# Wout preparation: split in natural layout and transposed by DMA instead of by TensorE through PSUM

A Trainium2 kernel in raw Bass, reviewed for correctness before it was run.

## The reference

~~~python
import numpy as np
import jax
import jax.numpy as jnp
def _softmax(x, axis=-1):
    return jax.nn.softmax(x, axis=axis)
def _gelu(x):
    return jax.nn.gelu(x, approximate=True)
def _silu(x):
    return jax.nn.silu(x)
def _sigmoid(x):
    return jax.nn.sigmoid(x)
def _layernorm(x, axis=-1, eps=1e-05):
    m = jnp.mean(x, axis=axis, keepdims=True)
    v = jnp.var(x, axis=axis, keepdims=True)
    return (x - m) / jnp.sqrt(v + eps)
def _scatter_add(tgt, idx, src, axis=0):
    return tgt.at[idx].add(src)
def _segment_sum(src, seg, n):
    return jax.ops.segment_sum(src, seg, n)
kernel_name = 'mk_xattn_ffn_d1_seqx_r2_ae0200'
def setup_inputs(seed: int=0):
    np.random.seed(seed)
    _w = jnp.asarray
    def _rec_inputs():
        import jax
        import jax.numpy as jnp
        _rk = jax.random.key(seed)
        x = 7.22e-05 + 1 * jax.random.normal(jax.random.fold_in(_rk, 1), (8, 1024, 1024), jnp.float32)
        _lenS = 1024 - jax.random.randint(jax.random.fold_in(_rk, 7), (8,), 0, max(1, 1024 // 4) + 1, jnp.int32)
        _lenS2 = 64 - jax.random.randint(jax.random.fold_in(_rk, 8), (8,), 0, max(1, 64 // 4) + 1, jnp.int32)
        _ctx_512P = jax.random.normal(jax.random.fold_in(_rk, 11), (8, 16, 256), jnp.float32)
        _ctx_512c = jax.random.dirichlet(jax.random.fold_in(_rk, 511), 0.3 * jnp.ones((16,), jnp.float32), (8, 64))
        _ctx_512t = jnp.einsum('bsk,bkd->bsd', _ctx_512c, _ctx_512P)
        _ctx_512t = _ctx_512t * jax.lax.rsqrt(jnp.mean(jnp.square(_ctx_512t)) + 1e-12) * 0.953939
        ctx_512 = -0.000514642 + 1.00011 * (_ctx_512t + 0.3 * jax.random.normal(jax.random.fold_in(_rk, 611), (8, 64, 256), jnp.float32))
        return (x, ctx_512)
    x, ctx_512 = _rec_inputs()
    def _L0_xattn_setup():
        import jax, jax.numpy as jnp
        import numpy as np
        B, S, H, NH, L = (2, 1024, 1024, 16, 256)
        HD = H // NH
        key = jax.random.key(seed)
        k1, k2, k3, k4, k5 = jax.random.split(key, 5)
        scale = 0.02
        return {'q': jax.random.normal(k1, (B, S, H), dtype=jnp.float32), 'latent_kv': jax.random.normal(k2, (B, S, L), dtype=jnp.float32), 'Wq': jax.random.normal(k3, (H, H), dtype=jnp.float32) * scale, 'Wkv_expand': jax.random.normal(k4, (2 * H, L), dtype=jnp.float32) * scale, 'Wout': jax.random.normal(k5, (H, H), dtype=jnp.float32) * scale}
    _L0_xattn_all = _L0_xattn_setup()
    _L0_xattn_in = {k: v for k, v in _L0_xattn_all.items() if k in ('Wq', 'Wkv_expand', 'Wout')}
    del _L0_xattn_all
    def _L0_ffn_setup():
        import jax, jax.numpy as jnp
        import numpy as np
        E4M3_MAX = 448.0
        def _quant_e4m3(t):
            amax = jnp.max(jnp.abs(t)).astype(jnp.float32)
            scale = jnp.maximum(amax / E4M3_MAX, 1e-12)
            fp8 = (t.astype(jnp.float32) / scale).astype(jnp.float8_e4m3fn)
            return (fp8, scale)
        def _scaled_mm(a_fp8, b_fp8, sa, sb):
            acc = jnp.matmul(a_fp8.astype(jnp.float32), b_fp8.astype(jnp.float32))
            return (acc * (sa * sb)).astype(jnp.bfloat16)
        key = jax.random.key(seed)
        k1, k2 = jax.random.split(key)
        x = jax.random.normal(k1, (4, 1024, 1024), dtype=jnp.bfloat16)
        weight = (jax.random.normal(k2, (1024, 1024), dtype=jnp.bfloat16) * 0.02).astype(jnp.bfloat16)
        return {'x': x, 'weight': weight}
    _L0_ffn_all = _L0_ffn_setup()
    _L0_ffn_in = {k: v for k, v in _L0_ffn_all.items() if k in ('weight',)}
    del _L0_ffn_all
    return {'x': x, 'ctx_512': ctx_512, 'L0_xattn_Wq': _L0_xattn_in['Wq'], 'L0_xattn_Wkv_expand': _L0_xattn_in['Wkv_expand'], 'L0_xattn_Wout': _L0_xattn_in['Wout'], 'L0_ffn_weight': _L0_ffn_in['weight']}
def reference(x, ctx_512, L0_xattn_Wq, L0_xattn_Wkv_expand, L0_xattn_Wout, L0_ffn_weight):
    import jax
    import jax.numpy as jnp
    def _L0_xattn_ref(q, latent_kv, Wq, Wkv_expand, Wout):
        import jax, jax.numpy as jnp
        import numpy as np
        B, S, H, NH, L = (2, 1024, 1024, 16, 256)
        HD = H // NH
        b, sq, _ = q.shape
        sk = latent_kv.shape[1]
        qp = q @ Wq.T
        kv = latent_kv @ Wkv_expand.T
        k, v = jnp.split(kv, 2, axis=-1)
        qh = qp.reshape(b, sq, NH, HD).transpose(0, 2, 1, 3)
        kh = k.reshape(b, sk, NH, HD).transpose(0, 2, 1, 3)
        vh = v.reshape(b, sk, NH, HD).transpose(0, 2, 1, 3)
        inv_sqrt_d = 1.0 / jnp.sqrt(jnp.float32(HD))
        scores = jnp.einsum('bhqd,bhkd->bhqk', qh, kh) * inv_sqrt_d
        causal = jnp.tril(jnp.ones((sq, sk), dtype=bool))
        scores = jnp.where(causal, scores, jnp.finfo(scores.dtype).min)
        attn = jax.nn.softmax(scores, axis=-1)
        out = jnp.einsum('bhqk,bhkd->bhqd', attn, vh)
        out = out.transpose(0, 2, 1, 3).reshape(b, sq, H)
        return out @ Wout.T
    def _L0_ffn_ref(x, weight):
        import jax, jax.numpy as jnp
        import numpy as np
        E4M3_MAX = 448.0
        def _quant_e4m3(t):
            amax = jnp.max(jnp.abs(t)).astype(jnp.float32)
            scale = jnp.maximum(amax / E4M3_MAX, 1e-12)
            fp8 = (t.astype(jnp.float32) / scale).astype(jnp.float8_e4m3fn)
            return (fp8, scale)
        def _scaled_mm(a_fp8, b_fp8, sa, sb):
            acc = jnp.matmul(a_fp8.astype(jnp.float32), b_fp8.astype(jnp.float32))
            return (acc * (sa * sb)).astype(jnp.bfloat16)
        w_fp8, w_scale = _quant_e4m3(weight)
        x2d = x.reshape(-1, x.shape[-1])
        x_fp8, x_scale = _quant_e4m3(x2d)
        out2d = _scaled_mm(x_fp8, w_fp8.T, x_scale, w_scale)
        return out2d.reshape(*x.shape[:-1], out2d.shape[-1])
    x = x + _L0_xattn_ref(_layernorm(x, axis=-1), ctx_512, L0_xattn_Wq, L0_xattn_Wkv_expand, L0_xattn_Wout)
    x = x + _L0_ffn_ref(_layernorm(x, axis=-1), L0_ffn_weight)
    return x
_drawn_inputs = setup_inputs
def setup_inputs(seed=0):
    import zlib
    import numpy as np
    out = dict(_drawn_inputs(seed))
    spreads = {}
    factors = {'L0_xattn_Wq': 4.578}
    for name, (base, spread) in spreads.items():
        noise = np.random.default_rng([zlib.crc32(name.encode()), seed]).standard_normal(out[name].shape)
        drawn = base * np.exp(spread * noise) if base else spread * noise
        out[name] = jnp.asarray(drawn.astype(out[name].dtype))
    for name, factor in factors.items():
        out[name] = (out[name] * factor).astype(out[name].dtype)
    return out
~~~

## The kernel before

This version passed the check below.

Parts that the change does not touch are left out, as marked.

~~~python
from contextlib import ExitStack
import concourse.bass as bass
from concourse import mybir
F32 = mybir.dt.float32
F16 = mybir.dt.float16
BF16 = mybir.dt.bfloat16
U32 = mybir.dt.uint32
ALU = mybir.AluOpType
ACT = mybir.ActivationFunctionType
AX = mybir.AxisListType
ROWS_MAX = bass.bass_isa.ReduceOp.max
P = 128
HD = 64
LN_EPS = 1e-5
E4M3_MAX = 448.0
AMAX_TO = 2.0 ** 13
M_SCALE = 2.0 ** -20
N_SCALE = 2.0 ** -14
XN_SCALE = 2.0 ** 10
P_SCALE = 2.0 ** 14
KV_TO = 2.0 ** 14
AMAX_FLOOR = 2.0 ** -40
ROUND_SHIFT = 2.0 ** 20
ROUND_UNDER = 2.0 ** 20 - 4.0
ROUND_UNDER = 2.0 ** 20 - 4.0
ROUND_LEAST = 1.5 * 2.0 ** 14
EXPONENT_BITS = 0x7F800000
HALF_BIT = 0x00400000
MASKED = -3.0e38
def xattn_ffn_kernel(nc, x, ctx, Wq, Wkv, Wout, Wffn, out):
    B, S, H = x.shape
    SK, L = ctx.shape[1:]
    NH = H // HD
    NP = NH // 2
    CT = H // P
    LT = L // P
    TB = S // P
    T = B * TB
    KEYS = B * SK
    HALF = 512
    REST = SK - 1
    RH = NH // 2 * REST
# ... lines 43 to 45 left out
    with ExitStack() as scope:
        def sb(name, shape, dt):
            return scope.enter_context(nc.sbuf_tensor(name, shape, dt))
        def sem(name):
            return scope.enter_context(nc.semaphore(name))
        x1_dram = nc.dram_tensor("x1_scratch", [T * P, H], F32, kind="Internal").ap()
        kv_dram = nc.dram_tensor("kv_scratch", [2, P, 2 * NP, KEYS], F16, kind="Internal").ap()
# ... lines 53 to 110 left out
        ps_all = scope.enter_context(nc.psum_tensor("ps_all", [P, 4 * H], F32))
        ps_s, ps_o, ps_x, ps_p = (ps_all[:, i * H:(i + 1) * H] for i in range(4))
        def flat(t):
            return t[:].rearrange("p a b c -> p (a b c)")
        wq_f = flat(m_buf).bitcast(F32).rearrange("p (j c) -> p j c", c=H)
        wout_f = flat(n_buf).bitcast(F32).rearrange("p (a c) -> p a c", c=H)
        wkv_f = tile_space[:, 8:12, :].rearrange("p a (b l) -> p (a b) l", l=L)
        ctx_f = tile_space[:, 12, :].rearrange("p (a l) -> p a l", l=L)
        ctx_t, ctx_d = (tile_space[:, i, :].rearrange("p (a k) -> p a k", a=LT) for i in (3, 2))
        wkv_t = wo_t[:, 1].rearrange("p j c -> p (j c)").bitcast(F32).rearrange("p (a q) -> p a q", a=LT)
        w8_flat = w8_raw[:].rearrange("p j c -> p (j c)").bitcast(F16)
        k_split = [w8_flat[:, i:i + 4096].rearrange("p (j k) -> p j k", k=KEYS) for i in (0, 4096)]
        V_SLOTS = (9, 10, 11, 2)
        v_split = [tile_space[:, i, :].bitcast(F16).rearrange("p (s j k) -> p s j k", s=2, k=KEYS) for i in V_SLOTS]
        wq_nat = [wq_stack[:].rearrange("p (j e) c -> p e j c", e=2)[:, s] for s in (0, 1)]
        peak_spread = [tile_space[:, 6, 0:2 * P], tile_space[:, 6, 2 * P:3 * P], tile_space[:, 6, 3 * P:4 * P],
                       tile_space[:, 3, 0:P]]
        PEAK_PS = [ps_p[:, 0:2 * P], ps_s[:, 0:P], ps_o[:, 0:P], ps_o[:, 0:P]]
        unread = [tile_space[:, i, :] for i in (12, 7)]
        NG = 2 * NP
        EVEN, ODD = slice(0, HD), slice(HD, P)
        const_made = sem("const_made")
        got_ctx = sem("got_ctx")
        got_wkv = [sem(f"got_wkv{q}") for q in range(4)]
        got_wq = [sem(f"got_wq{i}") for i in range(4)]
        got_wout = [sem(f"got_wout{i}") for i in range(4)]
        turned = sem("turned")
        turned_read = sem("turned_read")
        ctx_made = sem("ctx_made")
        key0_made = sem("key0_made")
        kv_read = sem("kv_read")
        peak_rows = sem("peak_rows")
        peak_turned = sem("peak_turned")
        peak_read = sem("peak_read")
        wout_sum = sem("wout_sum")
        wkv_sum = sem("wkv_sum")
        wout_hi = sem("wout_hi")
        wout_lo = sem("wout_lo")
        wout_full = sem("wout_full")
        k_stored = sem("k_stored")
        scales_made = sem("scales_made")
        dve_step = sem("dve_step")
        kv_hi = sem("kv_hi")
        wq_hi = sem("wq_hi")
        wq_split = sem("wq_split")
        kv_stored = sem("kv_stored")
        got_k = sem("got_k")
        got_v = sem("got_v")
# ... lines 159 to 230 left out
        LAST_COLS = (slice(0, HALF), slice(HALF, HALF + HALF // 2), slice(HALF + HALF // 2, H))
        LAST_PS = (ps_s, ps_s, ps_o)
# ... lines 233 to 244 left out
            return n if isinstance(n, int) and n < 2 else n + 1 if parity == 0 else n - 1
        y_ps = [ps_all[:, 0:H], ps_all[:, HALF:HALF + H]]
        r_ps = ps_all[:, 3 * HALF:4 * HALF].bitcast(BF16)
        u_ps = [ps_x, ps_p]
        ORDER0 = "soxsoxposxpos"
        SLOTS0 = [(ps_s, ps_o, ps_x, ps_p)["soxp".index(k)] for k in ORDER0]
        EARLIER0 = [max((m for m in range(n) if ORDER0[m] == ORDER0[n]), default=None) for n in range(13)]
        KV_USES = (3, 4, 5, 6, 9, 10, 11, 12)
        PEAKS_AT = 2
        WOUT_PS = [(ps_o, ps_p, ps_x)[i] for i in (0, 1, 2, 0, 1, 2, 1, 0)]
        WOUT_AT = {1: 3, 2: 4, 3: 5, 4: 6, 5: 7}
        FIRST_PAIR_AT, SECOND_PAIR_AT = 6, 8
        def is_step(tt, n):
            return isinstance(tt, int) and tt == n
        QUAD = CT // 2
        grow_ps = [ps_p, ps_x]
        AMAX_AT = {(1, 2): (0, 1), (1, 3): (2, 3), (1, 4): (4, 5), (1, 5): (6, 7)}
        QUANT_AT = {(3 + a // 2, 2 + a % 2 * 2): a for a in range(CT)}
        def uses(b, grown, c):
            return b * CT + grown * QUAD + c // 2
        PASSES = ((0, 0), (0, 1), (1, 0))
# ... lines 266 to 269 left out
        FIRST_PAIRS_AT = {2: 2, 4: 3}
        PAIRS_AT = {0: 1, 5: 2, 8: 3}
        NEXT_PAIR_AT = 2
        KEYS_AT_S = {6: (0, 1)}
        KEYS_AT_O = {2: (2, 3), 5: (4, 5), 8: (6, 7)}
# ... lines 275 to 295 left out
        def _(sp):
# ... lines 297 to 313 left out
            for i in range(4):
                quarter = slice(2 * i, 2 * i + 2)
                sp.dma_start(wout_f[:, quarter, :], wout_rows[:, quarter, :]).then_inc(got_wout[i], 16)
            def load_k(of):
                for s in range(2):
# ... lines 319 to 324 left out
            def turn_p(t, e):
                sp.dma_start_transpose(pt_blocks[e], p_rows2.rearrange("p s n -> p (s n)")).then_inc(p_turned, 16)
            def first_v(g2):
                part = slice(2 * g2, 2 * g2 + 2)
                sp.wait_ge(kv_read, 5 + g2)
                for s in range(2):
                    sp.dma_start(v_rows[:, s, part, :], v_split[g2][:, s, :, 0:SK]).then_inc(got_v, 16)
                for s in range(2):
                    sp.dma_start(kv_dram[s, :, NP + 2 * g2:NP + 2 * g2 + 2, :], v_split[g2][:, s]).then_inc(kv_stored, 16)
            sp.wait_ge(x_lo, 1)
            turn_x(0, 0)
            load_x(xa, got_xa, 2, 0)
            sp.wait_ge(kv_read, 4)
            for s, src in enumerate(k_split):
                sp.dma_start(kv_dram[s, :, 0:NP, :], src).then_inc(k_stored, 16)
            for g2 in range(4):
                first_v(g2)
            sp.wait_ge(x_lo, 2)
            turn_x(1, 1)
            load_x(xa, got_xa, 3, 1)
            sp.wait_ge(kv_stored, 128)
            load_x(xr, got_xr, 0, 0)
            sp.wait_ge(p_lo, 1)
            turn_p(0, 0)
            def next_k(b):
                sp.wait_ge(grow_full[1], uses(b - 1, 0, CT - 1) + 1)
                load_k(lambda s: kv_dram[s, :, 0:NP, bass.ds(b * SK, SK)])
            def next_v(b):
                sp.wait_ge(grow_full[1], uses(b - 1, 1, CT - 1) + 1)
                load_v(lambda s: kv_dram[s, :, NP:NG, bass.ds(b * SK, SK)])
            def load_w8(half):
                part = slice(4 * half, 4 * half + 4)
# ... lines 357 to 456 left out
        def _(pe):
# ... lines 458 to 470 left out
            for lt in range(LT):
                for a in range(KEYS // P):
                    mm = nc.tensor.transpose(to[:, (lt * 4 + a) * P:(lt * 4 + a + 1) * P],
                                             ctx_f[:, a, lt * P:(lt + 1) * P], ident[:])
            mm.then_inc(turned, 1)
            def turn_wkv(q):
                pe.wait_ge(got_wkv[q], 16)
                to = next_slot()
                for lt in range(LT):
                    for a in range(4):
                        mm = nc.tensor.transpose(to[:, (lt * 4 + a) * P:(lt * 4 + a + 1) * P],
                                                 wkv_f[:, 4 * q + a, lt * P:(lt + 1) * P], ident[:])
                mm.then_inc(turned, 1)
            def expand(g2):
                if g2 == 0:
# ... lines 486 to 488 left out
                for half in range(2):
                    g = 2 * g2 + half
                    for lt in range(LT):
                        mm = nc.tensor.matmul(to[:, half * HALF:(half + 1) * HALF],
                                              wkv_t[:, lt, g * P:(g + 1) * P], of[:, lt, :],
                                              start=(lt == 0), stop=(lt == LT - 1))
                mm.then_inc(turned, 1)
            def turn_peaks(i):
                pe.wait_ge(peak_rows, i + 1)
                for k in range(2 if i == 0 else 1):
                    mm = nc.tensor.transpose(PEAK_PS[i][:, k * P:(k + 1) * P], peak_spread[i][:, k * P:(k + 1) * P], ident[:])
                mm.then_inc(peak_turned, 1)
            turn_wkv(0)
            turn_wkv(1)
            turn_peaks(0)
            pe.wait_ge(turned_read, 3)
            for g2 in range(3):
                expand(g2)
            pe.wait_ge(peak_read, 1)
            expand(3)
            pe.wait_ge(kv_read, 1)
            turn_peaks(1)
            turn_wkv(2)
            pe.wait_ge(peak_read, 2)
            turn_wkv(3)
            pe.wait_ge(turned_read, 4)
# ... lines 515 to 517 left out
            expand(5)
            pe.wait_ge(peak_read, 3)
            expand(6)
            expand(7)
            def make_m(ct, n, keys=lambda s, j: k_rows[:, s, j, :]):
                to = grow_ps[ct % 2]
                if not is_step(n, 0):
                    pe.wait_ge(grow_free[ct % 2], n)
                for j in range(NP):
                    for i, (ws, ks) in enumerate(PASSES):
                        for k, rows in enumerate((EVEN, ODD)):
                            h = 2 * j + k
                            mm = nc.tensor.matmul(to[:, place(h) * SK:(place(h) + 1) * SK],
                                                  wq_nat[ws][rows, j, ct * P:(ct + 1) * P], keys(ks, j)[rows],
                                                  start=(i == 0), stop=(i == len(PASSES) - 1))
                mm.then_inc(grow_full[ct % 2], 1)
            def first_m(ct):
                make_m(ct, ct // 2, lambda s, j: k_split[s][:, j, 0:SK])
            WOUT_FREE = ((peak_read, 4), (grow_free[0], 4), (grow_free[1], 4), (wout_lo, 1), (wout_lo, 2),
                         (wout_lo, 3), (wout_lo, 5), (wout_lo, 4))
            def turn_wout(j):
                pe.wait_ge(got_wout[3], 16)
                pe.wait_ge(*WOUT_FREE[j])
                for a in range(CT):
                    mm = nc.tensor.transpose(WOUT_PS[j][:, a * P:(a + 1) * P], wout_f[:, a, j * P:(j + 1) * P], ident[:])
                mm.then_inc(wout_full, 1)
            def make_n_pair(b, m):
                if is_step(b, 0):
                    pe.wait_ge(wout_lo, (7, 7, 7, 8)[m])
                for k in range(2):
                    pe.wait_ge(grow_free[k], uses(b, 1, 2 * m + k))
                for i, (vs, ws) in enumerate(PASSES):
                    for half in range(2):
                        cols = slice(half * HALF, (half + 1) * HALF)
                        for q, j in enumerate((2 * m, 2 * m + 1)):
                            keys = (EVEN, ODD)[q]
                            for k, rows in enumerate((EVEN, ODD)):
                                mm = nc.tensor.matmul(grow_ps[k][keys, cols], v_rows[rows, vs, j, :],
                                                      wo_t[rows, ws, j, cols],
                                                      start=(i == 0), stop=(i == len(PASSES) - 1))
                                if i == len(PASSES) - 1 and half == 1 and q == 1:
                                    mm.then_inc(grow_full[k], 1)
            def scores(left, weave=lambda c: None, ready=lambda c: None):
                for c in range(CT):
# ... lines 562 to 569 left out
                    if c == CT - 1:
                        mm.then_inc(s_full, 1)
                    weave(c + 1)
            def split_product(to, left, right, full, weave=lambda c: None, ready=lambda c: None, block=lambda c: c):
                for c in range(CT):
# ... lines 575 to 582 left out
                    if c == CT - 1:
                        mm.then_inc(full, 1)
                    weave(c + 1)
            def turn(to, tile, full, by=ident):
                for c in range(CT):
                    mm = nc.tensor.transpose(to[:, c * P:(c + 1) * P], tile[:, c * P:(c + 1) * P], by[:])
                mm.then_inc(full, 1)
            def turn_w8(a):
                pe.wait_ge(w8_ready, a + 1)
# ... lines 592 to 599 left out
            def step(b, tt, e, t):
# ... lines 601 to 605 left out
                if not known or t + 1 < T:
# ... lines 607 to 611 left out
                        pe.wait_ge(got_k, 32 * b + 32)
                        if b == 2:
                            pe.wait_ge(w_scale_made, 1)
                        if b >= 3:
                            pe.wait_ge(w8_ready, 2 * (b - 2))
                    def between(c):
                        if n_here and t != 0 and c in PAIRS_AT:
                            make_n_pair(b, PAIRS_AT[c])
                        if known and t == 0:
                            if c in WOUT_AT:
                                turn_wout(WOUT_AT[c])
                            if c == FIRST_PAIR_AT:
                                make_n_pair(0, 0)
                            if c == SECOND_PAIR_AT:
                                make_n_pair(0, 1)
                        if m_next:
                            for k in KEYS_AT_S.get(c, ()):
                                make_m(k, uses(b + 1, 0, k))
                    def m_chunk(c):
                        if m_last:
                            pe.wait_ge(grow_free[c % 2], uses(b + 1, 0, c) + 1)
                    between(0)
                    scores(xt_buf[1 - e], between, m_chunk)
                if last and 1 <= tt <= W8_EARLY:
                    turn_w8(tt - 1)
                if b == 2 and is_step(tt, 5):
                    pe.wait_ge(w_amax_rows, 1)
                    nc.tensor.transpose(ps_x[:, 0:P], w_spread, ident[:]).then_inc(w_amax_turned, 1)
                if known and t == T - 1:
                    pe.wait_ge(last_p_ready, 2)
# ... lines 642 to 649 left out
                elif known and t == T - 1:
                    for k, cols in enumerate(LAST_COLS):
                        if k == 2:
                            pe.wait_ge(x1_ready, t + 1)
                        for c in range(CT):
                            for i, (ls, rs) in enumerate(PASSES):
                                mm = nc.tensor.matmul(LAST_PS[k][:, cols], pt_buf[e][:, ls, c * P:(c + 1) * P],
                                                      n_buf[:, rs, c, cols], start=(c == 0 and i == 0),
                                                      stop=(c == CT - 1 and i == len(PASSES) - 1))
                        mm.then_inc((o_part, o_part, o_full)[k], 1)
                elif known and t == T - 2:
                    def last_p(c):
                        if c in (6, 7):
                            turn_last_p(c - 6)
                    split_product(ps_o, pt_buf[e], n_buf, o_full, last_p)
                else:
                    def n_chunk(c):
                        if n_here:
                            pe.wait_ge(grow_free[c % 2], uses(b, 1, c) + 1)
                    if known and t == 0:
                        pe.wait_ge(wout_lo, CT)
                    def next_n(c):
                        if known and t == 0 and c in FIRST_PAIRS_AT:
                            make_n_pair(0, FIRST_PAIRS_AT[c])
                        if is_step(tt, TB - 1) and c == NEXT_PAIR_AT:
                            pe.wait_ge(got_v, 32 * b + 160)
                            make_n_pair(b + 1, 0)
                    split_product(ps_o, pt_buf[e], n_buf, o_full, next_n, n_chunk, n_block)
            pe.wait_ge(wq_split, 4)
            pe.wait_ge(kv_read, 6)
            for c in range(2):
                first_m(c)
            pe.wait_ge(x_turned, 16)
            pe.wait_ge(kv_read, 8)
            def first_chunk(c):
                pe.wait_ge(grow_free[c % 2], c // 2 + 1)
                if c + 2 < CT:
                    first_m(c + 2)
                if c == PEAKS_AT:
                    turn_peaks(3)
            scores(xt_buf[0], ready=first_chunk)
            for j in range(3):
                turn_wout(j)
            for b in range(B):
                batch(pe, b, step, unroll=(b == B - 1))
            for a in range(W8_EARLY, CT):
                turn_w8(a)
            def turn_r(count, m, buf, first=False):
                pe.wait_ge(r_ready, count)
                if not first:
                    pe.wait_ge(rt_ready, m)
                turn(r_ps, r_t[buf], r_full, ident_bf)
            def linear(t, e, left, between=None):
                for k in range(2):
# ... lines 704 to 712 left out
                    if k == 0 and is_step(t, T - 1):
                        mm.then_inc(y_half, 1)
                    if k == 0 and between is not None:
                        between()
                mm.then_inc(y_full, 1)
            def linear_pair(q, i, last=False):
                t = q * 8 + 2 * i
# ... lines 720 to 725 left out
            pe.wait_ge(x_amax_rows, 1)
            nc.tensor.transpose(ps_o[:, 0:P], spread, ident[:]).then_inc(x_amax_turned, 1)
            pe.wait_ge(w8_read, CT)
            pe.wait_ge(x1_ready, T + 1)
# ... lines 730 to 742 left out
        def _(act):
            def copy_out(n, to):
                act.wait_ge(turned, n + 1)
                nc.scalar.activation(to, SLOTS0[n][:].rearrange("p (a k) -> p a k", a=2),
                                     ACT.Copy).then_inc(turned_read, 1)
            def split_wq_hi(i):
                pairs = slice(2 * i, 2 * i + 2)
                nc.scalar.activation(wq_nat[0][:, pairs, :], wq_f[:, pairs, :], ACT.Copy,
                                     scale=to_f16[:, 0:1]).then_inc(wq_hi, 1)
            def copy_wkv(n, q):
                copy_out(n, wkv_t[:, :, q * HALF:(q + 1) * HALF])
            def split_kv_hi(n, to, col):
                act.wait_ge(turned, n + 1)
                nc.scalar.activation(to, SLOTS0[n][:].rearrange("p (a k) -> p a k", a=2),
                                     ACT.Copy, scale=to_f16[:, col:col + 1]).then_inc(kv_hi, 1)
            def split_k_hi(g2):
                split_kv_hi(3 + g2, k_split[0][:, 2 * g2:2 * g2 + 2, :], 1)
            def split_v_hi(g2):
                split_kv_hi(9 + g2, v_split[g2][:, 0], 3)
            def sum_wout(a):
                act.wait_ge(got_wout[a // 2], 16)
                if a >= 2:
                    act.wait_ge(wout_sum, a - 1)
                nc.scalar.activation(unread[a % 2], wout_f[:, a, :], ACT.Abs, accum_out=peaks[:, a:a + 1]).then_inc(wout_sum, 1)
            def split_wout_hi(j):
                act.wait_ge(wout_full, j + 1)
                nc.scalar.activation(wo_t[:, 0, j, :], WOUT_PS[j][:], ACT.Copy, scale=to_f16[:, 2:3]).then_inc(wout_hi, 1)
            def take_n(c, n):
                act.wait_ge(grow_full[c % 2], n + 1)
                nc.scalar.activation(n_buf[:, 0, n_block(c), :], grow_ps[c % 2][:], ACT.Copy,
                                     scale=N_SCALE).then_inc(grow_hi[c % 2], 1)
            def take_m(c, n):
                act.wait_ge(grow_full[c % 2], n + 1)
                nc.scalar.activation(keys_of(0, c), rest_of(grow_ps[c % 2][:]), ACT.Copy,
                                     scale=M_SCALE).then_inc(grow_hi[c % 2], 1)
            def x_high(t, e):
                act.wait_ge(xn_ready, t + 1)
                if not is_step(t, 0):
                    act.wait_ge(x_turned, 16 * t)
                nc.scalar.activation(x_rows2[:, 0, :], xn[e], ACT.Copy, scale=XN_SCALE).then_inc(x_hi, 1)
            def p_high(t):
                act.wait_ge(p_ready, t + 1)
                if not is_step(t, 0):
                    act.wait_ge(p_turned, 16 * t)
                nc.scalar.activation(p_rows2[:, 0, :], pr, ACT.Copy, scale=P_SCALE).then_inc(p_hi, 1)
            def exponentials(t):
                act.wait_ge(s_read, t + 1)
                nc.scalar.activation(ex, sub, ACT.Exp, scale=score_scale[:]).then_inc(exp_done, 1)
            def deviations(t, e):
                act.wait_ge(mean_ready, t + 1)
                nc.scalar.activation(dev[e], x1[e], ACT.Abs, bias=neg_mean[e][:]).then_inc(dev_ready, 1)
            def quotients(a, t):
                act.wait_ge(w_scale_made, 1)
                act.wait_ge(p_lo, t + 1)
                if a > 0:
                    act.wait_ge(w8_ready, a)
                nc.scalar.activation(sub, w8_raw[:, a, :], ACT.Copy, scale=small[:, 5:6]).then_inc(w_quot, 1)
            def w_magnitudes(a, t):
                act.wait_ge(w_value, a + 1)
                act.wait_ge(p_lo, t + 2)
                nc.scalar.activation(sub, ps_p[:], ACT.Abs, scale=ROUND_UNDER).then_inc(w_magnitude, 1)
            def copy_w8(a):
                act.wait_ge(w8_full, a + 1)
                nc.scalar.activation(w8_t[:, :, a * P:(a + 1) * P], w8_ps[a % 4].rearrange("p (c o) -> p c o", c=CT),
                                     ACT.Copy).then_inc(w8_read, 1)
            def step(b, tt, e, t):
                known = isinstance(t, int)
# ... lines 810 to 857 left out
                if known and t == T - 2:
                    act.wait_ge(last_p_turned, 1)
                    nc.scalar.activation(pt_buf[1 - e][:, 0, :], last_p_ps[0], ACT.Copy).then_inc(last_p_ready, 1)
                if piece is not None:
                    w_magnitudes(piece, t)
# ... lines 863 to 872 left out
            act.wait_ge(got_wkv[2], 16)
            nc.scalar.activation(tile_space[:, 8, :], tile_space[:, 10, :], ACT.Abs, accum_out=peaks[:, 8:9]).then_inc(wkv_sum, 1)
            split_k_hi(2)
            split_k_hi(3)
# ... lines 877 to 887 left out
            split_v_hi(1)
            sum_wout(3)
            split_v_hi(2)
            sum_wout(4)
            split_v_hi(3)
            for c in range(3):
                take_m(c, c // 2)
                sum_wout(5 + c)
            x_high(1, 1)
            for c in range(3, CT):
                take_m(c, c // 2)
            act.wait_ge(scales_made, 4)
            split_wout_hi(0)
            split_wout_hi(1)
            exponentials(0)
            for j in range(2, 6):
                split_wout_hi(j)
            p_high(0)
            split_wout_hi(6)
            split_wout_hi(7)
            for b in range(B):
                batch(act, b, step, unroll=True)
            for a in range(W8_EARLY, CT):
                copy_w8(a)
            def magnitudes(n, j):
                e = j % 2
                t, i = tile_of(n, e), tile_of(j, e) if isinstance(n, int) and n < 2 else j + 1 - 2 * e
                act.wait_ge(got_x1[i], (t - i) * (16 // X2) + 16)
                if not (isinstance(n, int) and n < 2):
                    act.wait_ge(r_ready, n - 1)
                nc.scalar.activation(u_ps[e], x2[i], ACT.Abs, bias=quant_b20[:, bass.ds(t, 1)],
                                     scale=quant_a20[:, bass.ds(t, 1)]).then_inc(u_ready, 1)
            def values(n, j):
                e = j % 2
                t, i = tile_of(n, e), j + 1 - 2 * e
                act.wait_ge(a_done, n - 1)
                nc.scalar.activation(v_t[e], x2[i], ACT.Identity, bias=quant_b[:, bass.ds(t, 1)],
                                     scale=quant_a[:, bass.ds(t, 1)]).then_inc(v_ready, 1)
            def scaled(t, e, first=False):
                act.wait_ge(y_full, t + 1)
                if not first:
                    act.wait_ge(sum_ready, t - 1)
                nc.scalar.activation(y_t[e], y_ps[e], ACT.Copy, scale=small[:, 8:9]).then_inc(y_ready, 1)
            AHEAD = 5
            act.wait_ge(w8_read, CT)
# ... lines 933 to 954 left out
            for k in range(2):
                cols = slice((1 - k) * HALF, (2 - k) * HALF)
                act.wait_ge((y_half, y_full)[k], (1, T)[k])
                nc.scalar.activation(y_t[1][:, cols], y_ps[1][:, cols], ACT.Copy,
                                     scale=small[:, 8:9]).then_inc(y_part, 1)
        @block.vector
        def _(dve):
# ... lines 962 to 966 left out
            def powers(cols, n, to=AMAX_TO):
# ... lines 968 to 970 left out
                then(nc.vector.tensor_scalar(from_f16[:, cols], amax4_all[:, cols], 1.0 / to, None, ALU.mult))
                nc.vector.reciprocal(to_f16[:, cols], from_f16[:, cols]).then_inc(scales_made, 1)
                dve.wait_ge(scales_made, n)
            def wkv_sums(q):
# ... lines 975 to 988 left out
                dve.wait_ge(kv_hi, KV_USES.index(n) + 1)
                nc.vector.scalar_tensor_tensor(out=lo, in0=SLOTS0[n][:].rearrange("p (a k) -> p a k", a=2),
                                               scalar=to_f16[:, col:col + 1], in1=hi, op0=ALU.mult,
                                               op1=ALU.subtract).then_inc(kv_read, 1)
            def split_k_lo(g2):
                part = slice(2 * g2, 2 * g2 + 2)
                split_kv_lo(3 + g2, k_split[1][:, part, :], k_split[0][:, part, :], 1)
            def split_v_lo(g2):
                split_kv_lo(9 + g2, v_split[g2][:, 1], v_split[g2][:, 0], 3)
            def split_wout_lo(j):
                dve.wait_ge(wout_hi, j + 1)
                nc.vector.scalar_tensor_tensor(out=wo_t[:, 1, j, :], in0=WOUT_PS[j][:], scalar=to_f16[:, 2:3],
                                               in1=wo_t[:, 0, j, :], op0=ALU.mult,
                                               op1=ALU.subtract).then_inc(wout_lo, 1)
            def take_n(c, n):
                dve.wait_ge(grow_hi[c % 2], n + 1)
                nc.vector.scalar_tensor_tensor(out=n_buf[:, 1, n_block(c), :], in0=grow_ps[c % 2][:], scalar=N_SCALE,
                                               in1=n_buf[:, 0, n_block(c), :], op0=ALU.mult,
                                               op1=ALU.subtract).then_inc(grow_free[c % 2], 1)
            def take_m(c, n):
                dve.wait_ge(grow_hi[c % 2], n + 1)
                nc.vector.scalar_tensor_tensor(out=keys_of(1, c), in0=rest_of(grow_ps[c % 2][:]), scalar=M_SCALE,
                                               in1=keys_of(0, c), op0=ALU.mult,
                                               op1=ALU.subtract).then_inc(grow_free[c % 2], 1)
            def x_low(t, e):
                dve.wait_ge(x_hi, t + 1)
                nc.vector.scalar_tensor_tensor(out=x_rows2[:, 1, :], in0=xn[e], scalar=XN_SCALE, in1=x_rows2[:, 0, :],
                                               op0=ALU.mult, op1=ALU.subtract).then_inc(x_lo, 1)
            def p_low(t):
                dve.wait_ge(p_hi, t + 1)
                nc.vector.scalar_tensor_tensor(out=p_rows2[:, 1, :], in0=pr, scalar=P_SCALE, in1=p_rows2[:, 0, :],
                                               op0=ALU.mult, op1=ALU.subtract).then_inc(p_lo, 1)
            def variance(t, e):
                dve.wait_ge(got_xa[e], (t - e) * 8 + 16)
# ... lines 1023 to 1029 left out
            def normalise(t, e):
                dve.wait_ge(rstd_ready, t + 1)
                nc.vector.tensor_scalar(xn[e], xa[e], mv_a[e][:, 0:1], rstd[e][:], ALU.subtract,
                                        ALU.mult).then_inc(xn_ready, 1)
            def heads(ap):
                return ap.rearrange("p (h k) -> p h k", h=NH)
            def across(ap):
                return ap.unsqueeze(2).to_broadcast([P, NH, SK])
            def mask_scores(t):
                dve.wait_ge(s_full, t + 1)
                for half in range(2):
                    bank = rest_scores[:, half]
                    mm = nc.vector.tensor_tensor(bank, bank, causal[:, 1:SK].unsqueeze(1).to_broadcast([P, NH // 2, REST]),
                                                 ALU.add)
                mm.then_inc(masked, 1)
            def maxima(t, masks=None):
                if masks is None:
# ... lines 1047 to 1057 left out
            def sums(t):
                dve.wait_ge(exp_done, t + 1)
                nc.vector.tensor_reduce(hsum[:], heads(ex), AX.X, ALU.add).then_inc(sum_done, 1)
            def probabilities(t):
                dve.wait_ge(sum_done, t + 1)
                nc.vector.reciprocal(hinv[:], hsum[:]).then_inc(inv_done, 1)
# ... lines 1064 to 1199 left out
            def all_peaks(i, to):
                dve.wait_ge(peak_turned, i + 1)
                nc.vector.tensor_reduce(to, PEAK_PS[i].rearrange("p (k q) -> p k q", q=P), AX.X,
                                        ALU.max).then_inc(peak_read, 1)
                dve.wait_ge(peak_read, i + 1)
            dve.wait_ge(got_ctx, 16)
            then(nc.vector.tensor_reduce(small[:, 8:9], ctx_f, AX.XY, ALU.max, apply_absolute_value=True))
# ... lines 1207 to 1251 left out
            variance(1, 1)
            take_m(1, 0)
            normalise(1, 1)
            take_m(2, 1)
            dve.wait_ge(wout_sum, CT)
            then(nc.vector.tensor_reduce(small[:, 15:16], peaks[:, 0:8], AX.X, ALU.max))
            spread_peaks(3, small[:, 15:16])
            x_low(1, 1)
            take_m(3, 1)
            take_m(4, 2)
            all_peaks(3, amax4_all[:, 2:3])
            powers(slice(2, 3), 4)
            for c in range(5, CT):
                take_m(c, c // 2)
            then(nc.vector.tensor_scalar(out_scale[:], from_f16[:, 2:3], from_f16[:, 3:4],
                                         1.0 / (N_SCALE * P_SCALE), ALU.mult, ALU.mult))
            nc.vector.memset(wait_carrier[:], 0.0).then_inc(x1_ready, 1)
            dve.wait_ge(kv_stored, 128)
            mask_scores(0)
            maxima(0, masks=1)
            for j in range(3):
                split_wout_lo(j)
            sums(0)
            split_wout_lo(3)
            split_wout_lo(4)
            probabilities(0)
            split_wout_lo(5)
            p_low(0)
            split_wout_lo(6)
            split_wout_lo(7)
            for b in range(B):
                batch(dve, b, step, unroll=True)
            edge = small[:, 8:14]
            dve.wait_ge(got_xr[1], (T - 2) * 8 + 16)
            dve.wait_ge(x1_stored[1], (T - 2) * 8)
            for n, cols in enumerate(LAST_COLS):
                dve.wait_ge((o_part, o_part, o_full)[n], (1, 2, T)[n])
                nc.vector.scalar_tensor_tensor(out=x1[1][:, cols], in0=LAST_PS[n][:, cols], scalar=out_scale[:],
                                               in1=xr[1][:, cols], op0=ALU.mult,
                                               op1=ALU.add).then_inc((end_step, end_step, x1_ready)[n], 1)
# ... lines 1292 to 1321 left out
            then(nc.vector.scalar_tensor_tensor(out=quant_b[:], in0=mean1[:], scalar=-1.0, in1=quant_a[:], op0=ALU.mult,
                                                op1=ALU.mult))
            nc.vector.tensor_scalar(quant_a20, quant_a[:], ROUND_UNDER, None, ALU.mult).then_inc(quant_ready, 1)
            nc.vector.tensor_scalar(quant_b20, quant_b[:], ROUND_UNDER, None, ALU.mult).then_inc(quant_ready, 1)
            nc.vector.tensor_scalar(small[:, 8:9], small[:, 6:7], small[:, 4:5], None, ALU.mult).then_inc(quant_ready, 1)
            def first_values(t):
                dve.wait_ge(got_x1[t], 16)
# ... lines 1329 to 1385 left out
_INS = ['x', 'ctx_512', 'L0_xattn_Wq', 'L0_xattn_Wkv_expand', 'L0_xattn_Wout', 'L0_ffn_weight']
_OUTS = [((8, 1024, 1024), 'float32')]
def kernel(**inputs):
# ... lines 1389 to 1394 left out
    for name in _INS:
        a = _np.ascontiguousarray(inputs[name])
        arrays[f"in_{name}_dram"] = a
        args.append(nc.dram_tensor(f"in_{name}_dram", a.shape, _mybir.dt.from_np(a.dtype), kind="ExternalInput").ap())
    for i, (shape, dtype) in enumerate(_OUTS):
        dt = _mybir.dt.from_np(_np.dtype(dtype))
        args.append(nc.dram_tensor(f"out_{i}_dram", shape, dt, kind="ExternalOutput").ap())
# ... lines 1402 to 1405 left out
~~~

## The change

The change takes the eight turns of Wout, each of eight 128x128-block transposes, off TensorE and out of PSUM. Each row block of Wout is scaled and split into an f16 high and low half in its natural layout, ScalarE writing the high half and VectorE the low half. SP then turns each [128, 2048] block with one DMA transpose straight into `wo_t`. Three blocks are staged in tile slots 6, 7 and 12, and the other five go over Wout rows already consumed, so no extra SBUF is needed and the second tile's scores are no longer interleaved with Wout turns.

~~~diff
--- before.py
+++ after.py
@@ -122,12 +122,15 @@
         k_split = [w8_flat[:, i:i + 4096].rearrange("p (j k) -> p j k", k=KEYS) for i in (0, 4096)]
         V_SLOTS = (9, 10, 11, 2)
         v_split = [tile_space[:, i, :].bitcast(F16).rearrange("p (s j k) -> p s j k", s=2, k=KEYS) for i in V_SLOTS]
         wq_nat = [wq_stack[:].rearrange("p (j e) c -> p e j c", e=2)[:, s] for s in (0, 1)]
+        wout_split = [tile_space[:, i, :].bitcast(F16) for i in (6, 7, 12)] + [
+            flat(n_buf)[:, a * 2048:(a + 1) * 2048] for a in range(CT - 3)]
         peak_spread = [tile_space[:, 6, 0:2 * P], tile_space[:, 6, 2 * P:3 * P], tile_space[:, 6, 3 * P:4 * P],
                        tile_space[:, 3, 0:P]]
         PEAK_PS = [ps_p[:, 0:2 * P], ps_s[:, 0:P], ps_o[:, 0:P], ps_o[:, 0:P]]
         unread = [tile_space[:, i, :] for i in (12, 7)]
+        wo_blocks = wo_t[:].rearrange("p s j c -> p (s j) c")
         NG = 2 * NP
         EVEN, ODD = slice(0, HD), slice(HD, P)
         const_made = sem("const_made")
         got_ctx = sem("got_ctx")
@@ -145,9 +148,9 @@
         wout_sum = sem("wout_sum")
         wkv_sum = sem("wkv_sum")
         wout_hi = sem("wout_hi")
         wout_lo = sem("wout_lo")
-        wout_full = sem("wout_full")
+        wout_turned = sem("wout_turned")
         k_stored = sem("k_stored")
         scales_made = sem("scales_made")
         dve_step = sem("dve_step")
         kv_hi = sem("kv_hi")
@@ -250,11 +253,9 @@
         SLOTS0 = [(ps_s, ps_o, ps_x, ps_p)["soxp".index(k)] for k in ORDER0]
         EARLIER0 = [max((m for m in range(n) if ORDER0[m] == ORDER0[n]), default=None) for n in range(13)]
         KV_USES = (3, 4, 5, 6, 9, 10, 11, 12)
         PEAKS_AT = 2
-        WOUT_PS = [(ps_o, ps_p, ps_x)[i] for i in (0, 1, 2, 0, 1, 2, 1, 0)]
-        WOUT_AT = {1: 3, 2: 4, 3: 5, 4: 6, 5: 7}
-        FIRST_PAIR_AT, SECOND_PAIR_AT = 6, 8
+        FIRST_PAIR_AT, SECOND_PAIR_AT = 7, 8
         def is_step(tt, n):
             return isinstance(tt, int) and tt == n
         QUAD = CT // 2
         grow_ps = [ps_p, ps_x]
@@ -330,8 +331,11 @@
                 for s in range(2):
                     sp.dma_start(v_rows[:, s, part, :], v_split[g2][:, s, :, 0:SK]).then_inc(got_v, 16)
                 for s in range(2):
                     sp.dma_start(kv_dram[s, :, NP + 2 * g2:NP + 2 * g2 + 2, :], v_split[g2][:, s]).then_inc(kv_stored, 16)
+            def turn_wout(a):
+                sp.wait_ge(wout_lo, a + 1)
+                sp.dma_start_transpose(wo_blocks[:, :, a * P:(a + 1) * P], wout_split[a]).then_inc(wout_turned, 16)
             sp.wait_ge(x_lo, 1)
             turn_x(0, 0)
             load_x(xa, got_xa, 2, 0)
             sp.wait_ge(kv_read, 4)
@@ -341,10 +345,14 @@
                 first_v(g2)
             sp.wait_ge(x_lo, 2)
             turn_x(1, 1)
             load_x(xa, got_xa, 3, 1)
+            for a in range(4):
+                turn_wout(a)
             sp.wait_ge(kv_stored, 128)
             load_x(xr, got_xr, 0, 0)
+            for a in range(4, CT):
+                turn_wout(a)
             sp.wait_ge(p_lo, 1)
             turn_p(0, 0)
             def next_k(b):
                 sp.wait_ge(grow_full[1], uses(b - 1, 0, CT - 1) + 1)
@@ -532,19 +540,9 @@
                                                   start=(i == 0), stop=(i == len(PASSES) - 1))
                 mm.then_inc(grow_full[ct % 2], 1)
             def first_m(ct):
                 make_m(ct, ct // 2, lambda s, j: k_split[s][:, j, 0:SK])
-            WOUT_FREE = ((peak_read, 4), (grow_free[0], 4), (grow_free[1], 4), (wout_lo, 1), (wout_lo, 2),
-                         (wout_lo, 3), (wout_lo, 5), (wout_lo, 4))
-            def turn_wout(j):
-                pe.wait_ge(got_wout[3], 16)
-                pe.wait_ge(*WOUT_FREE[j])
-                for a in range(CT):
-                    mm = nc.tensor.transpose(WOUT_PS[j][:, a * P:(a + 1) * P], wout_f[:, a, j * P:(j + 1) * P], ident[:])
-                mm.then_inc(wout_full, 1)
             def make_n_pair(b, m):
-                if is_step(b, 0):
-                    pe.wait_ge(wout_lo, (7, 7, 7, 8)[m])
                 for k in range(2):
                     pe.wait_ge(grow_free[k], uses(b, 1, 2 * m + k))
                 for i, (vs, ws) in enumerate(PASSES):
                     for half in range(2):
@@ -617,11 +615,10 @@
                     def between(c):
                         if n_here and t != 0 and c in PAIRS_AT:
                             make_n_pair(b, PAIRS_AT[c])
                         if known and t == 0:
-                            if c in WOUT_AT:
-                                turn_wout(WOUT_AT[c])
                             if c == FIRST_PAIR_AT:
+                                pe.wait_ge(wout_turned, 16 * CT)
                                 make_n_pair(0, 0)
                             if c == SECOND_PAIR_AT:
                                 make_n_pair(0, 1)
                         if m_next:
@@ -666,9 +663,9 @@
                     def n_chunk(c):
                         if n_here:
                             pe.wait_ge(grow_free[c % 2], uses(b, 1, c) + 1)
                     if known and t == 0:
-                        pe.wait_ge(wout_lo, CT)
+                        pe.wait_ge(peak_read, 4)
                     def next_n(c):
                         if known and t == 0 and c in FIRST_PAIRS_AT:
                             make_n_pair(0, FIRST_PAIRS_AT[c])
                         if is_step(tt, TB - 1) and c == NEXT_PAIR_AT:
@@ -687,10 +684,8 @@
                     first_m(c + 2)
                 if c == PEAKS_AT:
                     turn_peaks(3)
             scores(xt_buf[0], ready=first_chunk)
-            for j in range(3):
-                turn_wout(j)
             for b in range(B):
                 batch(pe, b, step, unroll=(b == B - 1))
             for a in range(W8_EARLY, CT):
                 turn_w8(a)
@@ -763,11 +758,13 @@
                 act.wait_ge(got_wout[a // 2], 16)
                 if a >= 2:
                     act.wait_ge(wout_sum, a - 1)
                 nc.scalar.activation(unread[a % 2], wout_f[:, a, :], ACT.Abs, accum_out=peaks[:, a:a + 1]).then_inc(wout_sum, 1)
-            def split_wout_hi(j):
-                act.wait_ge(wout_full, j + 1)
-                nc.scalar.activation(wo_t[:, 0, j, :], WOUT_PS[j][:], ACT.Copy, scale=to_f16[:, 2:3]).then_inc(wout_hi, 1)
+            def split_wout_hi(a):
+                if a >= 3:
+                    act.wait_ge(wout_lo, a - 2)
+                nc.scalar.activation(wout_split[a][:, 0:H], wout_f[:, a, :], ACT.Copy,
+                                     scale=to_f16[:, 2:3]).then_inc(wout_hi, 1)
             def take_n(c, n):
                 act.wait_ge(grow_full[c % 2], n + 1)
                 nc.scalar.activation(n_buf[:, 0, n_block(c), :], grow_ps[c % 2][:], ACT.Copy,
                                      scale=N_SCALE).then_inc(grow_hi[c % 2], 1)
@@ -893,19 +890,22 @@
             for c in range(3):
                 take_m(c, c // 2)
                 sum_wout(5 + c)
             x_high(1, 1)
-            for c in range(3, CT):
-                take_m(c, c // 2)
+            take_m(3, 1)
+            take_m(4, 2)
             act.wait_ge(scales_made, 4)
             split_wout_hi(0)
-            split_wout_hi(1)
+            for c in range(5, CT):
+                take_m(c, c // 2)
+                split_wout_hi(c - 4)
+            split_wout_hi(4)
+            split_wout_hi(5)
             exponentials(0)
-            for j in range(2, 6):
-                split_wout_hi(j)
-            p_high(0)
             split_wout_hi(6)
             split_wout_hi(7)
+            act.wait_ge(wout_turned, 16 * 3)
+            p_high(0)
             for b in range(B):
                 batch(act, b, step, unroll=True)
             for a in range(W8_EARLY, CT):
                 copy_w8(a)
@@ -994,12 +994,12 @@
                 part = slice(2 * g2, 2 * g2 + 2)
                 split_kv_lo(3 + g2, k_split[1][:, part, :], k_split[0][:, part, :], 1)
             def split_v_lo(g2):
                 split_kv_lo(9 + g2, v_split[g2][:, 1], v_split[g2][:, 0], 3)
-            def split_wout_lo(j):
-                dve.wait_ge(wout_hi, j + 1)
-                nc.vector.scalar_tensor_tensor(out=wo_t[:, 1, j, :], in0=WOUT_PS[j][:], scalar=to_f16[:, 2:3],
-                                               in1=wo_t[:, 0, j, :], op0=ALU.mult,
+            def split_wout_lo(a):
+                dve.wait_ge(wout_hi, a + 1)
+                nc.vector.scalar_tensor_tensor(out=wout_split[a][:, H:2 * H], in0=wout_f[:, a, :], scalar=to_f16[:, 2:3],
+                                               in1=wout_split[a][:, 0:H], op0=ALU.mult,
                                                op1=ALU.subtract).then_inc(wout_lo, 1)
             def take_n(c, n):
                 dve.wait_ge(grow_hi[c % 2], n + 1)
                 nc.vector.scalar_tensor_tensor(out=n_buf[:, 1, n_block(c), :], in0=grow_ps[c % 2][:], scalar=N_SCALE,
@@ -1257,29 +1257,28 @@
             then(nc.vector.tensor_reduce(small[:, 15:16], peaks[:, 0:8], AX.X, ALU.max))
             spread_peaks(3, small[:, 15:16])
             x_low(1, 1)
             take_m(3, 1)
-            take_m(4, 2)
             all_peaks(3, amax4_all[:, 2:3])
             powers(slice(2, 3), 4)
+            take_m(4, 2)
+            split_wout_lo(0)
             for c in range(5, CT):
                 take_m(c, c // 2)
+                split_wout_lo(c - 4)
             then(nc.vector.tensor_scalar(out_scale[:], from_f16[:, 2:3], from_f16[:, 3:4],
                                          1.0 / (N_SCALE * P_SCALE), ALU.mult, ALU.mult))
             nc.vector.memset(wait_carrier[:], 0.0).then_inc(x1_ready, 1)
             dve.wait_ge(kv_stored, 128)
             mask_scores(0)
             maxima(0, masks=1)
-            for j in range(3):
-                split_wout_lo(j)
+            split_wout_lo(4)
+            split_wout_lo(5)
             sums(0)
-            split_wout_lo(3)
-            split_wout_lo(4)
-            probabilities(0)
-            split_wout_lo(5)
-            p_low(0)
             split_wout_lo(6)
             split_wout_lo(7)
+            probabilities(0)
+            p_low(0)
             for b in range(B):
                 batch(dve, b, step, unroll=True)
             edge = small[:, 8:14]
             dve.wait_ge(got_xr[1], (T - 2) * 8 + 16)
~~~

## The check

The check is the build for the chip, then a run in the instruction-level simulator with its race detector on. The run must end, and the outputs must be finite and agree with the reference within bounds. The ways it can end:

A. it passes
B. a data race: two accesses to the same memory (SBUF, PSUM or DRAM) that nothing orders, a PSUM bank conflict among them
C. a semaphore race: a wait that different increments can meet, or an increment or clear that is not ordered with a wait and can change what the wait sees
D. deadlock or hang: instructions wait on each other for ever, whether the build finds the cycle, the simulator stops, or the run times out
E. NaN or inf turns up in an output or on the way
F. wrong values: finite, but they differ from the reference by more than the check allows
G. a read of memory that was never written or still holds another tile's data, or an access out of bounds
H. the build refuses the kernel: no space, an operand or instruction that the hardware rules do not allow, or a check of the builder such as low-precision accumulation
I. the chip stops the program with an error

## The review, before the run

**Layout.** `wo_blocks[p, s*8+j, a*128+q]` receives `wout_split[a][q, s*1024+j*128+p]`. That equals half `s` of Wout[a*128+q, j*128+p], the same element the old PE transpose put in `wo_t[p, s, j, a*128+q]`. The dtype is 2 bytes, the source is [128, 2048] as in `turn_p`, and the destination starts at multiples of 256 bytes. Only the middle stride (1024 elements) is new. The split arithmetic is unchanged.

**In-place staging over `n_buf`.** `wout_split[3+k]` is the memory of `wout_f[:, k, :]`.
- `split_wout_hi(a)` waits `wout_lo >= a-2`, so `lo(a-3)` has finished reading that row.
- `lo(a)` waits `wout_hi >= a+1` and inherits that order.
- `take_n` later overwrites `n_buf`, but only after `grow_full`. PE raises that after `pe.wait_ge(wout_turned, 16 * CT)`, the full total of 128. Safe.

**Tiles 6, 7 and 12.** Earlier users are `peak_spread[0..2]`, `unread` and `ctx_f`. ACT waits `scales_made` 4 before `hi(0)`. DVE reaches that only after `wout_sum` CT and the peak reads, so these are closed. Slot assignments of `ex`, `sub` and `pr` are not visible. The `kv_stored` wait before `maxima` suggests the V slots.

**`wkv_t` under `wo_t[:, 1]`.** The first DMA write follows `lo(0)`. By then DVE should have passed the low split of the last `expand`. Safe.

**PSUM.** Wout no longer uses ps_o, ps_p or ps_x. The last early user of ps_o is peak turn 3, covered by `pe.wait_ge(peak_read, 4)`. `make_n_pair` keeps its `grow_free` waits of 4+m.

**Deadlock.**
- `hi(6)` needs `wout_lo` 4, which is met before `mask_scores`.
- `hi(7)` needs 5, which comes right after `maxima(0)`.
- `lo(6)` and `lo(7)` follow `sums(0)`, and ACT issues `exponentials(0)` before `hi(6)`.
- Moving `take_m(4, 2)` after `all_peaks(3)` is fine, because PE's `turn_peaks(3)` at c=2 needs only the third take on that bank to be pending, not done.
- SP's blocking waits depend on nothing that SP issues later.

**Least trusted: `act.wait_ge(wout_turned, 16 * 3)` before `p_high(0)`.** Its purpose is evident. Blocks 0 to 2 are staged in tiles 6, 7 and 12, and something written from `p_high` onward reuses them, `p_rows2` most likely. The wait should mean "DMAs 0, 1 and 2 have finished".

All eight transposes raise this one semaphore by 16. SP issues them with `sp.wait_ge(wout_lo, a + 1)` between them, plus `sp.wait_ge(kv_stored, 128)` and one load before DMA 4, so none waits for an earlier completion. DMA 3 needs `lo(3)`, which DVE runs before `mask_scores(0)`. DMA 4 needs `lo(4)`, which `hi(7)` itself awaits. By the time ACT reaches the wait, DMAs 0 to 3 can all be in flight, and possibly 4 to 7.

The value 48 can then be made of 0+1+2, of 0+1+3, or of partial engine counts from several transfers. The Trainium skill's "DMA: Bandwidth & Descriptors" says that completion is not FIFO per issuing engine. It also says that two in-flight DMAs sharing a semaphore can satisfy an intermediate wait before the earlier one has landed. DMA 2 may therefore still be reading tile 12 when ACT passes.

The rest of the kernel avoids this. `got_wout`, `got_wq` and `got_wkv` are lists with one semaphore per transfer. `kv_stored` (128) and `got_v` are awaited at the full total. `x_turned` is serialised, because `x_high` waits for `16 * t` before the next turn can be issued. This wait is the only visible one on a partial sum of concurrent DMAs. Per-DMA semaphores for the first three blocks, or waiting for all 128, would close it. A detector that trusts queue order would let it through. One that reports the unordered tile access itself would call it a data race.

Chances: A 0.17, B 0.12, C 0.60, D 0.03, E 0.01, F 0.02, G 0.01, H 0.03, I 0.01.

Forecast: C.

## The result

The version failed with a semaphore race.

~~~text
SemaphoreRace: Activation (I-11681) waits for semaphore $126 wout_turned >= 48, which can be met by SP (I-97) (incremented it to 16), SP (I-99) (incremented it to 32), SP (I-101) (incremented it to 48) and also by SP (I-101) (incremented it to 48), SP (I-103) (incremented it to 64), SP (I-107) (incremented it to 80): on hardware the wait may pass after either.
~~~

## The repair

A later version passed the same check. Against the failing version:

~~~diff
--- before.py
+++ after.py
@@ -143,19 +143,19 @@
         key0_made = sem("key0_made")
         kv_read = sem("kv_read")
         peak_rows = sem("peak_rows")
         peak_turned = sem("peak_turned")
         peak_read = sem("peak_read")
         wout_sum = sem("wout_sum")
         wkv_sum = sem("wkv_sum")
         wout_hi = sem("wout_hi")
         wout_lo = sem("wout_lo")
-        wout_turned = sem("wout_turned")
+        wout_turned = [sem(f"wout_turned{i}") for i in range(2)]
         k_stored = sem("k_stored")
         scales_made = sem("scales_made")
         dve_step = sem("dve_step")
         kv_hi = sem("kv_hi")
         wq_hi = sem("wq_hi")
         wq_split = sem("wq_split")
         kv_stored = sem("kv_stored")
         got_k = sem("got_k")
         got_v = sem("got_v")
@@ -328,19 +328,19 @@
             def first_v(g2):
                 part = slice(2 * g2, 2 * g2 + 2)
                 sp.wait_ge(kv_read, 5 + g2)
                 for s in range(2):
                     sp.dma_start(v_rows[:, s, part, :], v_split[g2][:, s, :, 0:SK]).then_inc(got_v, 16)
                 for s in range(2):
                     sp.dma_start(kv_dram[s, :, NP + 2 * g2:NP + 2 * g2 + 2, :], v_split[g2][:, s]).then_inc(kv_stored, 16)
             def turn_wout(a):
                 sp.wait_ge(wout_lo, a + 1)
-                sp.dma_start_transpose(wo_blocks[:, :, a * P:(a + 1) * P], wout_split[a]).then_inc(wout_turned, 16)
+                sp.dma_start_transpose(wo_blocks[:, :, a * P:(a + 1) * P], wout_split[a]).then_inc(wout_turned[min(a // 3, 1)], 16)
             sp.wait_ge(x_lo, 1)
             turn_x(0, 0)
             load_x(xa, got_xa, 2, 0)
             sp.wait_ge(kv_read, 4)
             for s, src in enumerate(k_split):
                 sp.dma_start(kv_dram[s, :, 0:NP, :], src).then_inc(k_stored, 16)
             for g2 in range(4):
                 first_v(g2)
             sp.wait_ge(x_lo, 2)
@@ -611,19 +611,20 @@
                         if b == 2:
                             pe.wait_ge(w_scale_made, 1)
                         if b >= 3:
                             pe.wait_ge(w8_ready, 2 * (b - 2))
                     def between(c):
                         if n_here and t != 0 and c in PAIRS_AT:
                             make_n_pair(b, PAIRS_AT[c])
                         if known and t == 0:
                             if c == FIRST_PAIR_AT:
-                                pe.wait_ge(wout_turned, 16 * CT)
+                                pe.wait_ge(wout_turned[0], 16 * 3)
+                                pe.wait_ge(wout_turned[1], 16 * 5)
                                 make_n_pair(0, 0)
                             if c == SECOND_PAIR_AT:
                                 make_n_pair(0, 1)
                         if m_next:
                             for k in KEYS_AT_S.get(c, ()):
                                 make_m(k, uses(b + 1, 0, k))
                     def m_chunk(c):
                         if m_last:
                             pe.wait_ge(grow_free[c % 2], uses(b + 1, 0, c) + 1)
@@ -897,19 +898,19 @@
             split_wout_hi(0)
             for c in range(5, CT):
                 take_m(c, c // 2)
                 split_wout_hi(c - 4)
             split_wout_hi(4)
             split_wout_hi(5)
             exponentials(0)
             split_wout_hi(6)
             split_wout_hi(7)
-            act.wait_ge(wout_turned, 16 * 3)
+            act.wait_ge(wout_turned[0], 16 * 3)
             p_high(0)
             for b in range(B):
                 batch(act, b, step, unroll=True)
             for a in range(W8_EARLY, CT):
                 copy_w8(a)
             def magnitudes(n, j):
                 e = j % 2
                 t, i = tile_of(n, e), tile_of(j, e) if isinstance(n, int) and n < 2 else j + 1 - 2 * e
                 act.wait_ge(got_x1[i], (t - i) * (16 // X2) + 16)
~~~

## Why

**The fault.** One semaphore counted eight transfers, and one waiter asked for part of the sum. SP runs `turn_wout(a)` for a = 0 to 7, and each trip ends in `.then_inc(wout_turned, 16)`, so the semaphore climbs to 128. Before `p_high(0)`, ScalarE executes `act.wait_ge(wout_turned, 16 * 3)`. That is meant to say that blocks 0, 1 and 2, staged in `tile_space` slots 6, 7 and 12, have been read. The number 48 does not say which transfers supplied it.

**How the message comes about.** Between two transposes SP executes only `sp.wait_ge(wout_lo, a + 1)`, plus `sp.wait_ge(kv_stored, 128)` and one load before trip 4. No trip waits for an earlier transpose to complete.

Counting the increments, the values 16, 32, 48, 64 and 80 belong to trips 0 to 4. So I-97, I-99, I-101, I-103 and I-107 are `turn_wout(0)` to `turn_wout(4)`.

By the time ScalarE reaches its wait it has passed `split_wout_hi(7)`. There `act.wait_ge(wout_lo, a - 2)` asked for 5, so `split_wout_lo(0)` to `split_wout_lo(4)` are done. The five transposes may therefore all be in flight. The low splits of blocks 5 to 7 do not depend on ScalarE's wait either, so all eight can be.

Three complete transfers make 48. The tool gives two such sets: trips 0, 1, 2 and trips 2, 3, 4. With partial engine counts from several transfers, one of blocks 0 to 2 may still be being read when ScalarE goes on.

The other waiter, `pe.wait_ge(wout_turned, 16 * CT)`, asks for 128. That is the sum of all eight, so no smaller set meets it. The message names only the ScalarE wait.

**The repair.** Two lines remove the ambiguity:
- `wout_turned = [sem(f"wout_turned{i}") for i in range(2)]`
- `.then_inc(wout_turned[min(a // 3, 1)], 16)`

The index is 0 for a = 0, 1, 2 and 1 for a = 3 to 7. Semaphore 0 therefore ends at 48 and semaphore 1 at 80. `act.wait_ge(wout_turned[0], 16 * 3)` now asks for everything that semaphore 0 ever receives, and only the three intended transposes raise it.

This is a cure and not a silencing. The wait now means what the ordering needs, while transposes 3 to 7 may still overlap it.

The two PE waits, 16 * 3 and 16 * 5, restate the old 128 over the two semaphores. They follow from the renaming and fix nothing of their own. The repair changes nothing else: staging, split order, layout and PSUM use stay as they were, and that version passed.

Raising ScalarE's wait to `16 * CT` on the single semaphore would also remove the ambiguity, at the price of holding `p_high(0)` for all eight transposes. Not run.

**Not settled.** Whether and where a write at or after `p_high(0)` reuses slots 6, 7 and 12 is in lines left out. `p_rows2` has the size of one slot, but its address is not shown. The run stopped at the semaphore report, so it does not show whether a tile was actually overwritten early.

## On a chip

Harm is possible on a chip. The Trainium skill's "DMA: Bandwidth & Descriptors" says that completion is not FIFO per issuing engine, and it reports stale data on trn2 when in-flight DMAs shared one semaphore. Here an early pass could let a staging slot be overwritten while a transpose still reads it, giving wrong Wout halves in `wo_t`; the reuse of the slot is in lines left out, and no chip run is shown.

## The review in hindsight

The forecast was right. The deciding step was to ask, for each wait on `wout_turned`, whether it was the full sum. 128 is the full sum and 48 is not, and nothing on SP orders one transpose after another. Following `split_wout_hi(7)` back to `wout_lo` 5 showed that trips 3 and 4 can be in flight at the wait, and the tool's second set is those two with trip 2. The review's example set was 0+1+3 where the tool printed trips 2, 3 and 4; the argument is the same.

Two safe lines were right but left their reasons out.
- "`kv_stored` (128) and `got_v` are awaited at the full total" does not say that the visible wait on `got_v`, `32 * b + 160`, is a running total over batches. As far as the printed lines show, it is the full total raised by then, because `next_v` holds each later load behind `sp.wait_ge(grow_full[1], uses(b - 1, 1, CT - 1) + 1)`.
- The `take_m(4, 2)` line speaks of "the third take on that bank". That is `take_m(4)` itself. At c = 2 the code waits for `c // 2 + 1` = 2, so `take_m(0)` and `take_m(2)` must be done and `take_m(4)` may be pending, as the line says.

Neither touches the outcome.

## What to carry to other kernels

When several DMAs raise one semaphore and none waits for the one before, a wait below the full sum does not tell which of them have finished. For each waiter, add up every increment that can arrive before the wait passes, partly finished transfers included, and check that only the intended set reaches the number. Look for this when work moves from an in-order engine to DMA and a second waiter needs only the first few transfers. Give that group its own semaphore and wait for its total.
